# A change to a kernel

A Trainium2 kernel in raw Bass. Each change is traced through the code before it is run; then its result is given, and at the end why.

## The inputs

The reference program's inputs, by name, type and shape:

~~~text
x: float32 [64, 128, 160]
ctx_2048: float32 [64, 77, 256]
fside_S_0: float32 [128]
L0_xattn_a1_wq: float32 [160, 1280]
L0_xattn_a1_wk: float32 [160, 1280]
L0_xattn_a1_wv: float32 [160, 1280]
L0_xattn_a1_wo: float32 [1280, 160]
L0_xattn_a1_bo: float32 [160]
L0_xattn_a2_wq: float32 [160, 1280]
L0_xattn_a2_wk: float32 [256, 1280]
L0_xattn_a2_wv: float32 [256, 1280]
L0_xattn_a2_wo: float32 [1280, 160]
L0_xattn_a2_bo: float32 [160]
L0_xattn_ff_w1: float32 [160, 1280]
L0_xattn_ff_b1: float32 [1280]
L0_xattn_ff_w2: float32 [640, 160]
L0_xattn_ff_b2: float32 [160]
L0_xattn_ln1_g: float32 [160]
L0_xattn_ln1_b: float32 [160]
L0_xattn_ln2_g: float32 [160]
L0_xattn_ln2_b: float32 [160]
L0_xattn_ln3_g: float32 [160]
L0_xattn_ln3_b: float32 [160]
L1_xattn_W_q: float32 [160, 160]
L1_xattn_W_k: float32 [256, 160]
L1_xattn_W_v: float32 [256, 160]
L1_xattn_W_k_ip: float32 [256, 160]
L1_xattn_W_v_ip: float32 [256, 160]
L1_xattn_W_out: float32 [160, 160]
L1_xattn_b_out: float32 [160]
~~~

## The kernel

This version passes the check below. Parts that the changes do not touch are left out, as marked.

~~~python
import concourse.bass as bass
from concourse import mybir
from contextlib import ExitStack
def xattn_program(nc: bass.Bass, D, out: bass.AP):
    fp32 = mybir.dt.float32
    f32r = mybir.dt.float32r
    ALU = mybir.AluOpType
    ACT = mybir.ActivationFunctionType
    AX = mybir.AxisListType.X
    x_dram, ctx_dram = D["x"], D["ctx_2048"]
    B, N, C = x_dram.shape
    T, E = ctx_dram.shape[1:]
    H, DH = 20, 64
    INNER = H * DH
    FF = 4 * C
    GB = 4
    GROUPS = B // GB
    NP = H // 2
    HB = GB // 2
    HT = HB * 128
    U0 = NP * 2
    M = C - 128
    NIP = 4
    TT = T - NIP
    TS = T + NIP + 1
    D1 = C // H
    GS = TT + NIP + 1
    GV = GS + 2 * D1
# ... lines 29 to 33 left out
    NL0 = 2 * U0
    F = FF // 128
    L1_SLOT = [0, 1, 2, 3, 5, 7, 9, 11, 13, 15, 18, 21, 24, 27, 30, 33, 38, 41, 44, 47]
    FIRST, LAST = -1, 73
    UNIT = {}
    for s in range(60):
        UNIT[s] = NL0 + L1_SLOT.index(s) if s in L1_SLOT else s - sum(x < s for x in L1_SLOT)
    SLOT = {n: s for s, n in UNIT.items()}
    NORM_SLOT = {(0, 0): 1, (0, 1): 8, (1, 0): SLOT[9] + 7, (1, 1): SLOT[19] + 7, (2, 0): SLOT[29] + 7,
                 (3, 0): 63, (2, 1): SLOT[39] + 7, (3, 1): 70}
    NORMS = list(NORM_SLOT)
    REAL_NORMS = [kh for kh in NORMS if kh[0] < 3]
    FF_SLOT = [58, 59, 60, 61, 62] + [68, 68, 68, 69, 69]
    DOWN_SLOT = [63, 70]
    Q1_SLOT = [65, 72]
    PREP_SLOT = [24, 28]
    VIP_SLOT = 62
    K1_SLOT = {0: 71, 1: 15}
    CTX1_SLOT = {0: 64, 1: 65, 2: 14, 3: 23}
    TAIL_SLOT = [SLOT[NL0 + W1 * b + W1 - 1] + 5 for b in range(GB)]
    ctx = ExitStack()
    with ctx:
        def sb(name, shape, dt=fp32):
            return ctx.enter_context(nc.sbuf_tensor(name, shape, dt))
        def split_weights(name, n):
            return (sb(name + "_hi", [128, n], f32r), sb(name + "_lo", [128, n], f32r),
                    sb(name + "_rem", [128, n], f32r))
# ... lines 61 to 67 left out
        w_2 = sb("w_2", [128, FF // 128, C])
# ... lines 69 to 71 left out
        w_kip = sb("w_kip", [128, 2, C])
        w_vip = sb("w_vip", [128, 2, C])
        w_out = sb("w_out", [128, C])
        w_out_rem = sb("w_out_rem", [128, C])
        ln_g = sb("ln_g", [128, 3, C])
        ln_b = sb("ln_b", [128, 3, C])
        bias = sb("bias", [128, 4, C])
        b_1 = sb("b_1", [128, 2 * FF // 128])
        fside = sb("fside", [128, 1])
        ident = sb("ident", [128, 128])
        is_ip = sb("is_ip", [TS, 1])
        not_ip = sb("not_ip", [TS, 1])
        head_of_row = sb("head_of_row", [128, 4])
        own_head = sb("own_head", [H * NIP, H, D1])
        pick = sb("pick", [GB * NIP, GB, H * NIP])
        p_half = sb("p_half", [128, H])
        p_mhalf = sb("p_mhalf", [128, GB])
        xres = sb("xres", [128, GB, C])
        x1 = sb("x1", [128, GB, C])
        cin = sb("cin", [TS, HB, E])
        cT = sb("cT", [128, 2, 2, GB * TS], f32r)
        cipT = sb("cipT", [128, 2, GB * NIP])
        cst = sb("cst", [TS, 4, HB])
# ... lines 95 to 101 left out
        qk = sb("qk", [128, 2, 3, HT])
        v_sb = sb("v_sb", [128, 2, HB, 4, DH + 1])
        SE = sb("SE", [128, 3, 512])
        PTs = sb("PTs", [128, 2, 512])
        work = sb("work", [128, 1024])
        ON = work[:, 0:512].rearrange("p (i n) -> p i n", i=2)
        OTs = work[:, 512:1024].rearrange("p (i n) -> p i n", i=2)
        WOs = sb("WOs", [128, 2, HB, C])
        mx = sb("mx", [128, 2, 4])
        rs = sb("rs", [128, 2, 4])
        hT = sb("hT", [128, F, HT])
        gl = sb("gl", [128, 2, HT])
        q1T = sb("q1T", [128, 2, 2, HT])
        vip_sb = sb("vip_sb", [GB * NIP, C])
        vbd_sb = sb("vbd_sb", [H * NIP, 2, H, D1])
# ... lines 117 to 121 left out
        o1 = sb("o1", [128, 2, H, D1])
        sem4 = sb("sem4", [128, 2, H, NIP])
        ipTs = sb("ipTs", [H * NIP, 128])
        own16 = r20[:, 0, 0:16]
        gl_flat = gl[:, :, :].rearrange("p a n -> p (a n)")
        o1T, o1b = gl_flat[:, 0:256], gl_flat[:, 256:256 + C]
        kbd = hT[:, :, :].rearrange("p a n -> p (a n)")[:, 0:2 * HB * 4 * T]\
            .rearrange("p (r b h t) -> p r b h t", r=2, b=HB, h=4)
        csq = nx[0:TS, 0, :]
        gs = lt[:, :, :].rearrange("p b c -> p (b c)")[:, 0:4 * TT].rearrange("p (i t) -> p i t", i=4)
        PG = [ctx.enter_context(nc.psum_tensor(f"PG{i}", [128, 512], fp32)) for i in range(2)]
        PS = [ctx.enter_context(nc.psum_tensor(f"PS{i}", [128, 512], fp32)) for i in range(2)]
        PT = ctx.enter_context(nc.psum_tensor("PT", [128, 512], fp32))
        PV = ctx.enter_context(nc.psum_tensor("PV", [128, 512], fp32))
        PO = ctx.enter_context(nc.psum_tensor("PO", [128, 512], fp32))
        PW = ctx.enter_context(nc.psum_tensor("PW", [128, 512], fp32))
        def sem(name):
            return ctx.enter_context(nc.semaphore(name))
# ... lines 140 to 144 left out
        SPLITS = []
        for name, tiles in (("L0_xattn_a1_wq", w_q[0]), ("L0_xattn_a1_wk", w_k0), ("L0_xattn_a1_wv", w_v0),
                            ("L0_xattn_a2_wq", w_q[1]), ("L0_xattn_ff_w1", w_1), ("L1_xattn_W_q", w_q1)):
# ... lines 148 to 152 left out
            n = D[name].shape[1]
            for c in range(2):
                SPLITS.append(([(D[name][128 * c:128 * c + 128, :], 0, 128)], tile[:, c, 0, :], tile[:, c, 1, :], n))
        stage = [hT[:, :, :].rearrange("p a b -> p (a b)"), qk[:, :, :, :].rearrange("p a i b -> p (a i b)")]
        PLAIN = []
        for a, w in enumerate(("L0_xattn_a1_wo", "L0_xattn_a2_wo")):
            PLAIN.append((w_o[a][:, :, :], D[w].rearrange("(p k) n -> k p n", k=128)))
        PLAIN.append((w_2[:, :, :], D["L0_xattn_ff_w2"].rearrange("(p k) n -> k p n", k=128)))
        for w, t in (("L1_xattn_W_k_ip", w_kip), ("L1_xattn_W_v_ip", w_vip)):
            PLAIN.append((t[:, :, :], D[w].rearrange("(c k) n -> k c n", k=128)))
        PLAIN.append((w_out[:, :], D["L1_xattn_W_out"][0:128, :]))
        PLAIN.append((w_out_rem[96:128, :], D["L1_xattn_W_out"][128:C, :]))
        for k in range(3):
            PLAIN.append((ln_g[:, k, :], D[f"L0_xattn_ln{k + 1}_g"].partition_broadcast(128)))
            PLAIN.append((ln_b[:, k, :], D[f"L0_xattn_ln{k + 1}_b"].partition_broadcast(128)))
# ... lines 168 to 171 left out
        with nc.Block() as block:
            @block.sync
            def _(sp):
                count = [0, 0]
                for i, (parts, _, _, n) in enumerate(SPLITS):
                    if i >= 2:
                        sp.wait_ge(stage_used, i - 1)
                    for src, p0, p1 in parts:
                        sp.dma_start(stage[i % 2][p0:p1, 0:n], src).then_inc(stage_in[i % 2], 16)
            @block.scalar
            def _(act):
                for dst, src in PLAIN:
                    act.dma_start(dst, src, allow_slow_non_contiguous=True).then_inc(plain_in, 16)
                act.wait_ge(plain_in, 16 * len(PLAIN))
# ... lines 186 to 207 left out
            def _(pool):
                g = nc.gpsimd
                steps = [0]
                def done(ins):
                    steps[0] += 1
                    ins.then_inc(setup_pool, 1)
                    pool.wait_ge(setup_pool, steps[0])
# ... lines 215 to 229 left out
                done(g.tensor_tensor(head_of_row[:, :], own16[:, 0:4], own16[:, 4:8], ALU.add))
                done(g.tensor_tensor(head_of_row[:, :], head_of_row[:, :], own16[:, 8:12], ALU.add))
                done(g.tensor_tensor(head_of_row[:, :], head_of_row[:, :], own16[:, 12:16], ALU.add))
                done(g.memset(own_head[:, :, :], 1.0))
                done(g.affine_select(out=own_head[:, :, :], in_=own_head[:, :, :], compare_op=ALU.is_ge, fill=0.0,
                                     base=0, pattern=[[-NIP, H], [0, D1]], channel_multiplier=1))
                done(g.affine_select(out=own_head[:, :, :], in_=own_head[:, :, :], compare_op=ALU.is_ge, fill=0.0,
                                     base=NIP - 1, pattern=[[NIP, H], [0, D1]], channel_multiplier=-1))
                pk = pick[:, :, :].rearrange("p b (h n) -> p b h n", n=NIP)
                done(g.memset(pick[:, :, :], 0.0))
                done(g.affine_select(out=pk, in_=pk, compare_op=ALU.not_equal, fill=1.0, base=0,
                                     pattern=[[-NIP, GB], [0, H], [-1, NIP]], channel_multiplier=1))
        names = ["x_in", "c_in", "out_done0", "out_done1", "job_full",
                 "ln_stats", "ln_t", "rstd_done", "nx_done", "nT_act", "nT_dve", "bias_added",
                 "c_sq", "c_pow", "c_dve", "cT_act", "cT_dve",
                 "qk_done", "v_done",
# ... lines 246 to 251 left out
        S = {n: sem(n) for n in names}
        nums = sorted(x.num for x in S.values())
        assert nums == list(range(nums[0], nums[0] + len(nums)))
        def group_step(has_l0, has_l1, x_in, c_in, y_out):
            def unit_at(s):
                n = UNIT.get(s)
                return n if n is not None and (has_l0 if n < NL0 else has_l1) else None
            def l0_unit(s):
                n = unit_at(s)
                return n if n is not None and n < NL0 else None
            def norms_at(s):
                return [kh for kh in NORMS if has_l0 and NORM_SLOT[kh] == s]
            def preps_at(s):
                return [h for h in range(2) if has_l0 and PREP_SLOT[h] == s]
            PLACE = {unit_at(s): sum(unit_at(t) is not None for t in range(s)) for s in UNIT}
            def early_jobs(s):
                jobs = [("xT",) + kh for kh in norms_at(s - 1)]
                for b in range(GB):
                    for d, kind in ((2, "ipT"), (3, "ip"), (4, "oT1"), (5, "y")):
                        if has_l1 and s == TAIL_SLOT[b] + d:
                            jobs.append((kind, b))
                return jobs
            def mid_jobs(s):
                n = l0_unit(s + 2)
                return [("qk", n)] if n is not None else []
            def late_jobs(s):
                n = l0_unit(s - 1)
                jobs = [("v", n // 2)] if n is not None and n % 2 == 0 else []
                jobs += [("cT", h) for h in preps_at(s - 1)]
                for h in range(2):
                    if has_l0:
                        jobs += [("ff", i) for i in range(F * h, F * h + F) if FF_SLOT[i] == s]
                        if s == DOWN_SLOT[h]:
                            jobs.append(("down", h))
                        if s == Q1_SLOT[h]:
                            jobs.append(("q1", h))
                    if s == K1_SLOT[h] and (has_l1 if h else has_l0):
# ... lines 289 to 293 left out
            JOBS = [j for s in range(FIRST, LAST) for j in early_jobs(s) + mid_jobs(s) + late_jobs(s)]
            JOB = {name: n for n, name in enumerate(JOBS)}
            def nth(name):
                return sum(j[0] == name[0] for j in JOBS[:JOB[name] + 1])
            def read_out(name):
                last_read = {"xT": "nT_dve", "qk": "qk_done", "v": "v_done", "cT": "cT_dve", "ff": "h_done",
                             "down": "down_added", "q1": "q1_done", "k1": "kbd_done", "vip": "vip_done",
                             "ctx1": "gv_done", "ipT": "ipT_done", "ip": "o1_done", "oT1": "o1T_done", "y": "y_done"}
                return S[last_read[name[0]]], nth(name)
            def bank(name):
                return PG[JOB[name] % 2]
            with nc.Block() as block:
                def wait_gv_used(engine, b):
                    if has_l1:
                        engine.wait_ge(S["pv_done"], PLACE[NL0 + W1 * ((b + 2) % GB) + W1 - 1] + 1)
                @block.sync
                def _(sp):
                    def load_context(h):
                        for rows, t0, t1 in ((slice(0, T), 0, T), (slice(T, T + NIP), TT, T)):
                            sp.dma_start(cin[rows, :, :], c_in[HB * h:HB * h + HB, t0:t1, :].rearrange("b t e -> t b e"))\
                                .then_inc(S["c_in"], 16)
                    def store(b):
                        sp.wait_ge(S["y_done"], b + 1)
                        sp.dma_start(y_out[b], x1[:, b, :]).then_inc(S[f"out_done{b // HB}"], 16)
                    if has_l0:
                        sp.dma_start(xres[:, :, :], x_in.rearrange("b n c -> n b c")).then_inc(S["x_in"], 16)
                        load_context(0)
                    if has_l1:
                        store(0)
                    if has_l0:
                        sp.wait_ge(S["job_full"], JOB[("cT", 0)] + 1)
                        load_context(1)
                    if has_l1:
                        for b in range(1, GB):
                            store(b)
                        for h in range(2):
                            sp.wait_ge(S[f"out_done{h}"], 16 * HB)
                @block.tensor
                def _(pe):
# ... lines 333 to 335 left out
                    def rows160(ps, w, c0, h):
                        mm(ps, w[0][:, c0:c0 + 128], nT[:, h, 0, :], start=True, stop=False)
                        mm(ps, w[1][:, c0:c0 + 128], nT[:, h, 0, :], start=False, stop=False)
                        mm(ps, w[0][:, c0:c0 + 128], nT[:, h, 2, :], start=False, stop=False)
                        return mm(ps, w[2][:, c0:c0 + 128], nT[:, h, 1, :], start=False, stop=True)
                    def rows160_out(ps, w, c0, n, h, b):
                        t = slice(128 * b, 128 * b + 128)
                        mm(ps, nT[:, h, 0, t], w[0][:, c0:c0 + n], start=True, stop=False)
                        mm(ps, nT[:, h, 0, t], w[1][:, c0:c0 + n], start=False, stop=False)
                        mm(ps, nT[:, h, 2, t], w[0][:, c0:c0 + n], start=False, stop=False)
                        return mm(ps, nT[:, h, 1, t], w[2][:, c0:c0 + n], start=False, stop=True)
                    def ctx_cols(ps, w, c0, h):
                        for c in range(2):
                            for i, (hw, hc) in enumerate(SPLIT3):
                                last = mm(ps, w[:, c, hw, c0:c0 + 128], cT[:, c, hc, HB * TS * h:HB * TS * (h + 1)],
                                          start=(c == 0 and i == 0), stop=(c == 1 and i == 2))
                        return last
                    def ctx_rows(ps, w, c0, n, b, rows):
                        for c in range(2):
                            for i, (hw, hc) in enumerate(SPLIT3):
                                last = mm(ps, cT[:, c, hc, TS * b:TS * b + rows], w[:, c, hw, c0:c0 + n],
                                          start=(c == 0 and i == 0), stop=(c == 1 and i == 2))
                        return last
                    def job(name):
# ... lines 360 to 399 left out
                            rows160(ps[:, 0:HT], w_1, FF + 128 * t, h)
                            last = rows160(ps[:, HT:2 * HT], w_1, 128 * t, h)
                        elif kind == "down":
                            pe.wait_ge(S["h_done"], F * (i + 1))
                            for b in range(HB):
                                for t in range(F):
                                    last = mm(ps[:, C * b:C * b + C], hT[:, t, 128 * b:128 * b + 128], w_2[:, t, :],
                                              start=(t == 0), stop=(t == F - 1))
                        elif kind == "q1":
                            wait_nT(3, i)
                            for r in range(2):
# ... lines 411 to 422 left out
                        elif kind == "ctx1":
# ... lines 424 to 428 left out
                            if i < HB:
                                pe.wait_ge(S["vip_done"], 1)
                            last = mm(ps[0:H * NIP, TS + C:TS + 2 * C], pick[:, i, :], vip_sb[:, :], start=True, stop=True)
                        elif kind == "ipT":
                            pe.wait_ge(S["mask_done"], i + 1)
                            last = tr(ps[0:H * NIP, 0:128], sip[:, i % 2, :, :].rearrange("p h n -> p (h n)"), ident[:, :])
                        elif kind == "ip":
                            pe.wait_ge(S["ipT_done"], i + 1)
                            last = mm(ps[:, 0:C], ipTs[:, :], vbd_sb[:, i % 2, :, :].rearrange("p h d -> p (h d)"),
                                      start=True, stop=True)
                        elif kind == "oT1":
                            pe.wait_ge(S["o1_done"], i + 1)
                            tr(ps[:, 0:128], o1b[:, 0:128], ident[:, :])
                            last = tr(ps[:, 128:256], o1b[:, M:C], ident[:, :])
                        elif kind == "y":
                            pe.wait_ge(S["o1T_done"], i + 1)
                            mm(ps[:, 0:C], o1T[:, 0:128], w_out[:, :], start=True, stop=False)
                            last = mm(ps[:, 0:C], o1T[96:128, 128:256], w_out_rem[96:128, :], start=False, stop=True)
                        last.then_inc(S["job_full"], 1)
                    def wait_nT(k, h):
                        pe.wait_ge(S["nT_act"], NORMS.index((k, h)) + 1)
                        pe.wait_ge(S["nT_dve"], NORMS.index((k, h)) + 1)
                    def scores(n):
                        place = PLACE[n]
                        if place >= 2:
                            pe.wait_ge(S["sub_done"], place - 1)
                        ps = PS[place % 2]
                        if n < NL0:
                            J, kstep = (N, 128) if n < U0 else (T, TS)
                            pe.wait_ge(S["qk_done"], n + 1)
                            for i in range(4):
                                b, k = i // 2, qk[:, n % 2, 1 + i % 2, :]
# ... lines 461 to 472 left out
                    def probs_transposed(n):
                        place = PLACE[n]
                        pe.wait_ge(S["exp_done"], place + 1)
                        if place >= 1:
                            pe.wait_ge(S["pts_done"], place)
                        for i in range(4):
                            J = K0[n // U0] if n < NL0 else TT
                            last = tr(PT[0:J, 128 * i:128 * i + 128], SE[:, place % 3, J * i:J * i + J], ident[:, :])
                        last.then_inc(S["pt_done"], 1)
                    def probs_v(n):
# ... lines 483 to 486 left out
                        if n < NL0:
                            pe.wait_ge(S["v_done"], n // 2 + 1)
                            J = K0[n // U0]
# ... lines 490 to 504 left out
                    def out_transposed(n):
                        pe.wait_ge(S["on_done"], PLACE[n] + 1)
                        if n >= 1:
                            pe.wait_ge(S["ots_done"], n)
                        for b in range(HB):
                            last = tr(PO[:, 128 * b:128 * b + 128], ON[:, n % 2, 128 * b:128 * b + 128], ident[:, :])
                        last.then_inc(S["ot_done"], 1)
                    def out_projected(n):
                        pe.wait_ge(S["ots_done"], n + 1)
                        if n >= 1:
                            pe.wait_ge(S["wos_done"], n)
                        for b in range(HB):
                            last = mm(PW[:, C * b:C * b + C], OTs[:, n % 2, 128 * b:128 * b + 128],
                                      w_o[n // U0][:, n % NP, :], start=True, stop=True)
                        last.then_inc(S["wo_done"], 1)
# ... lines 520 to 537 left out
                def _(act):
                    a_ = nc.scalar.activation
                    def take(name):
                        act.wait_ge(S["job_full"], JOB[name] + 1)
                        return bank(name)
                    def job(name):
                        kind, i = name[0], name[-1]
                        if kind == "cT":
                            w = HB * TS
                            a_(cT[:, :, 0, w * i:w * i + w], take(name)[:, 0:2 * w].rearrange("p (c n) -> p c n", c=2),
                               ACT.Copy).then_inc(S["cT_act"], 1)
                        elif kind == "xT":
                            a_(nT[:, i, 0:2, :].rearrange("p r n -> p (r n)"), take(name)[:, :], ACT.Copy)\
# ... lines 551 to 558 left out
                        elif kind == "ff":
                            h, t = i // F, i % F
                            ps = take(name)
                            if i >= 2:
                                act.wait_ge(S["h_done"], i - 1)
                            a_(gl[:, i % 2, :], ps[:, 0:HT], ACT.Gelu, bias=b_1[:, F + t:F + t + 1])\
                                .then_inc(S["gelu_done"], 1)
                        elif kind == "q1":
                            a_(q1T[:, i, :, :].rearrange("p r n -> p (r n)"), take(name)[:, :], ACT.Copy)\
                                .then_inc(S["q1_done"], 1)
                        elif kind == "ctx1":
                            ps = take(name)
                            wait_gv_used(act, i)
                            a_(gv[:, i % 2, :, D1:D1 + TT], ps[0:TT, 0:TT].unsqueeze(1).to_broadcast([TT, NP, TT]), ACT.Copy)
                            a_(gv[:, i % 2, :, D1 + TT:D1 + T],
                               ps[0:TT, T:T + NIP].unsqueeze(1).to_broadcast([TT, NP, NIP]), ACT.Copy)\
                                .then_inc(S["gram_done"], 1)
                        elif kind == "ipT":
                            a_(ipTs[:, :], take(name)[0:H * NIP, 0:128], ACT.Copy).then_inc(S["ipT_done"], 1)
                        elif kind == "oT1":
                            a_(o1T, take(name)[:, 0:256], ACT.Copy).then_inc(S["o1T_done"], 1)
                    def wo_out(n):
                        act.wait_ge(S["wo_done"], n + 1)
                        if n >= 2:
                            act.wait_ge(S["x_done"], n - 1)
                        a_(WOs[:, n % 2, :, :].rearrange("p b c -> p (b c)"), PW[:, 0:HB * C], ACT.Copy)\
                            .then_inc(S["wos_done"], 1)
                    def pt_out(n):
                        place = PLACE[n]
                        act.wait_ge(S["pt_done"], place + 1)
                        if place >= 2:
                            act.wait_ge(S["pv_done"], place - 1)
                        J = K0[n // U0] if n < NL0 else TT
                        a_(PTs[0:J, place % 2, :], PT[0:J, :], ACT.Copy).then_inc(S["pts_done"], 1)
                    def ot_out(n):
                        act.wait_ge(S["ot_done"], n + 1)
                        if n >= 2:
                            act.wait_ge(S["wo_done"], n - 1)
                        a_(OTs[:, n % 2, :], PO[:, 0:HT], ACT.Copy).then_inc(S["ots_done"], 1)
                    def exp(n):
                        act.wait_ge(S["sub_done"], PLACE[n] + 1)
                        J, scale = (K0[n // U0], SCALE0) if n < NL0 else (TT, SCALE1)
                        e = SE[:, PLACE[n] % 3, 0:4 * J]
                        a_(e, e, ACT.Exp, scale=scale).then_inc(S["exp_done"], 1)
                    def context_squares(h):
                        act.wait_ge(S["c_in"], 32 * (h + 1))
                        if h:
                            act.wait_ge(S["c_dve"], HB * h)
                        for b in range(HB):
                            if b + h:
                                act.wait_ge(S["c_sq"], HB * h + b)
                            a_(csq, cin[:, b, :], ACT.Square, accum_out=cst[:, 0, b:b + 1]).then_inc(S["c_sq"], 1)
# ... lines 611 to 633 left out
                def _(dve):
                    v = nc.vector
                    chain = [0]
                    def then(ins):
                        chain[0] += 1
                        ins.then_inc(S["d_chain"], 1)
                        dve.wait_ge(S["d_chain"], chain[0])
                    def take(name):
                        dve.wait_ge(S["job_full"], JOB[name] + 1)
                        return bank(name)
                    def norm_stats(k, h):
                        if k == 0:
                            dve.wait_ge(S["x_in"], 16)
                        else:
                            dve.wait_ge(S["x_done"], U0 * (k - 1) + NP * (h + 1))
                        x = xres[:, HB * h:HB * h + HB, :]
                        for b in range(HB):
                            last = v.bn_stats(st6[:, b, :], x[:, b, :])
                        then(last)
                        for b in range(HB):
                            last = v.bn_aggr(mv[:, b, :], st6[:, b, :])
                        last.then_inc(S["ln_stats"], 1)
# ... lines 656 to 671 left out
                                                          ALU.mult, ALU.add)
                        last.then_inc(S["nx_done"], 1)
                    def l1_input(h):
                        dve.wait_ge(S["down_added"], h + 1)
                        x = x1[:, HB * h:HB * h + HB, :]
                        v.tensor_copy(nx[:, :, 0:128], x[:, :, 0:128])
                        for b in range(HB):
                            last = v.tensor_copy(nx[:, b, 128:256].rearrange("p (r m) -> p r m", m=M),
                                                 x[:, b, 128:C].unsqueeze(1).to_broadcast([128, 4, M]))
                        last.then_inc(S["nx_done"], 1)
                    def context_scale(h):
                        dve.wait_ge(S["c_pow"], h + 1)
                        then(v.tensor_scalar(cst[:, 2, :], cst[:, 1, :], EPS_L2, None, ALU.max))
                        then(v.reciprocal(cst[:, 3, :], cst[:, 2, :]))
                        then(v.tensor_scalar(cst[:, 2, :], cst[:, 3, :], is_ip[:, 0:1], not_ip[:, 0:1], ALU.mult, ALU.add))
                        for b in range(HB):
                            v.tensor_scalar(cin[:, b, :], cin[:, b, :], cst[:, 2, b:b + 1], None, ALU.mult)\
                                .then_inc(S["c_dve"], 1)
                    def job(name):
# ... lines 691 to 702 left out
                        elif kind == "xT":
                            ps = take(name)
                            dve.wait_ge(S["nT_act"], NORMS.index(name[1:]) + 1)
                            v.tensor_tensor(nT[:, i, 2, :], ps[:, 0:HT], nT[:, i, 0, :].bitcast(fp32), ALU.subtract)
                            v.tensor_tensor(nT[64:128, i, 1, :], ps[64:128, HT:2 * HT], nT[64:128, i, 1, :].bitcast(fp32),
# ... lines 708 to 712 left out
                        elif kind == "ff":
                            h, t = i // F, i % F
                            ps = take(name)
                            dve.wait_ge(S["gelu_done"], i + 1)
                            v.scalar_tensor_tensor(hT[:, t, :], ps[:, HT:2 * HT], b_1[:, t:t + 1], gl[:, i % 2, :],
                                                   ALU.add, ALU.mult).then_inc(S["h_done"], 1)
                        elif kind == "down":
                            ps = take(name)
                            dve.wait_ge(S["bias_added"], NORMS.index((2, i)) + 1)
                            if has_l1:
                                dve.wait_ge(S[f"out_done{i}"], 16 * HB)
                            v.tensor_tensor(x1[:, HB * i:HB * i + HB, :], ps[:, 0:HB * C].rearrange("p (b c) -> p b c", c=C),
                                            xres[:, HB * i:HB * i + HB, :], ALU.add)\
                                .then_inc(S["down_added"], 1)
                        elif kind == "k1":
                            ps, kw, iw = take(name), HB * TS, HB * NIP
                            for r in range(2):
# ... lines 730 to 740 left out
                        elif kind == "vip":
                            v.tensor_copy(vip_sb[:, :], take(name)[0:GB * NIP, 0:C]).then_inc(S["vip_done"], 1)
                        elif kind == "ctx1":
                            ps = take(name)
                            dve.wait_ge(S["gram_done"], nth(name))
                            wait_gv_used(dve, i)
                            for h in range(2):
                                v.tensor_copy(gv[:, i % 2, :, (D1 + GS) * h:(D1 + GS) * h + D1],
                                              ps[0:TT, TS:TS + C].rearrange("p (q h d) -> p q h d", h=2, d=D1)[:, :, h, :])
                            v.tensor_tensor(vbd_sb[:, i % 2, :, :],
                                            ps[0:H * NIP, TS + C:TS + 2 * C].rearrange("p (h d) -> p h d", d=D1),
                                            own_head[:, :, :], ALU.mult).then_inc(S["gv_done"], 1)
                        elif kind == "ip":
                            v.tensor_tensor(o1b, take(name)[:, 0:C], o1[:, i % 2, :, :].rearrange("p h d -> p (h d)"),
                                            ALU.add).then_inc(S["o1_done"], 1)
                        elif kind == "y":
                            v.tensor_tensor(x1[:, i, :], take(name)[:, 0:C], x1[:, i, :], ALU.add).then_inc(S["y_done"], 1)
                    def softmax_in(n):
                        place = PLACE[n]
                        dve.wait_ge(S["s_done"], place + 1)
                        J, step = (K0[n // U0],) * 2 if n < NL0 else (TT, T)
                        e = SE[:, place % 3, 0:4 * J]
                        sc = PS[place % 2][:, 0:4 * step].rearrange("p (i j) -> p i j", j=step)
                        v.tensor_reduce(mx[:, place % 2, :], sc[:, :, 0:J], AX, ALU.max).then_inc(S["mx_done"], 1)
                        dve.wait_ge(S["mx_done"], place + 1)
                        if place >= 3:
                            dve.wait_ge(S["pt_done"], place - 2)
                        last = v.tensor_tensor(e.rearrange("p (i j) -> p i j", j=J), sc[:, :, 0:J],
                                               mx[:, place % 2, :].unsqueeze(2).to_broadcast([128, 4, J]), ALU.subtract)
                        if n >= NL0:
                            b, w = (n - NL0) // W1, (n - NL0) % W1
                            last = v.tensor_copy(sip[:, b % 2, 4 * w:4 * w + 4, :], sc[:, :, TT:T])
                        last.then_inc(S["sub_done"], 1)
# ... lines 774 to 802 left out
                    def image_scores(b):
                        k, e = b % 2, sip[:, b % 2, :, :]
                        dve.wait_ge(S["n20_done"], b + 1)
                        then(v.tensor_tensor(r20[:, 1, :], r20[:, 0, :], rr[:, k, :], ALU.mult))
                        then(v.tensor_scalar(r20[:, 2, :], r20[:, 1, :], EPS_L2, None, ALU.max))
                        then(v.reciprocal(r20[:, 3, :], r20[:, 2, :]))
                        then(v.scalar_tensor_tensor(sem4[:, k, :, :], sem4[:, k, :, :], SEM_SCALE,
                                                    r20[:, 3, :].unsqueeze(2).to_broadcast([128, H, NIP]), ALU.mult, ALU.mult))
                        then(v.scalar_tensor_tensor(e, e, SCALE1, sem4[:, k, :, :], ALU.mult, ALU.add))
                        then(v.tensor_reduce(r20[:, 1, :], e, AX, ALU.max))
                        v.tensor_tensor(e, e, r20[:, 1, :].unsqueeze(2).to_broadcast([128, H, NIP]), ALU.subtract)\
                            .then_inc(S["sip_done"], 1)
                    def image_probs(b):
                        e = sip[:, b % 2, :, :]
                        dve.wait_ge(S["sipe_done"], b + 1)
                        then(v.tensor_reduce(r20[:, 2, :], e, AX, ALU.add))
                        then(v.reciprocal(r20[:, 3, :], r20[:, 2, :]))
                        then(v.tensor_scalar(r20[:, 2, :], r20[:, 3, :], fside[:, 0:1], None, ALU.mult))
                        v.tensor_tensor(e, e, r20[:, 2, :].unsqueeze(2).to_broadcast([128, H, NIP]), ALU.mult)\
                            .then_inc(S["mask_done"], 1)
# ... lines 823 to 853 left out
                    def then(ins):
                        own[0] += 1
                        ins.then_inc(S["pool_own"], 1)
                        pool.wait_ge(S["pool_own"], own[0])
                    def rstd_of(k, h):
                        pool.wait_ge(S["ln_stats"], REAL_NORMS.index((k, h)) + 1)
                        then(g.tensor_scalar(vp[:, :].unsqueeze(2), mv[:, :, 1:2], EPS_LN, None, ALU.add))
                        g.tensor_tensor(rstd[:, :], vp[:, :], p_mhalf[:, 0:HB], ALU.pow).then_inc(S["rstd_done"], 1)
                    def add_bias(k, h):
                        x = xres[:, HB * h:HB * h + HB, :]
                        if k < 3:
                            pool.wait_ge(S["ln_t"], REAL_NORMS.index((k, h)) + 1)
                        else:
                            x = x1[:, HB * h:HB * h + HB, :]
                            pool.wait_ge(S["nx_done"], NORMS.index((k, h)) + 1)
                        g.tensor_tensor(x, x, bias[:, k, :].unsqueeze(1).to_broadcast([128, HB, C]), ALU.add)\
                            .then_inc(S["bias_added"], 1)
                    def add_out(n):
                        a, h = n // U0, n // NP % 2
                        pool.wait_ge(S["wos_done"], n + 1)
                        if n % NP == 0:
                            pool.wait_ge(S["bias_added"], NORMS.index((a, h)) + 1)
                        if n >= 1:
                            pool.wait_ge(S["x_done"], n)
                        x = xres[:, HB * h:HB * h + HB, :]
                        g.tensor_tensor(x, x, WOs[:, n % 2, :, :], ALU.add).then_inc(S["x_done"], 1)
# ... lines 880 to 900 left out
_INS = ['x', 'ctx_2048', 'fside_S_0',
# ... lines 902 to 907 left out
def kernel(**inputs):
# ... lines 909 to 914 left out
    for name in _INS:
        a = _np.ascontiguousarray(inputs[name])
        arrays[f"in_{name}_dram"] = a
        aps[name] = nc.dram_tensor(f"in_{name}_dram", a.shape, _mybir.dt.from_np(a.dtype), kind="ExternalInput").ap()
    out = nc.dram_tensor("out_dram", inputs["x"].shape, _mybir.dt.float32, kind="ExternalOutput").ap()
# ... lines 920 to 923 left out
~~~

## The check

Each version is built for the chip and then run in the instruction-level simulator with its race detector on. The run must end, and the outputs must be finite and agree with the reference within bounds. A version can fail by a data race, a semaphore race, a deadlock, NaN or inf, wrong values, a read of memory that it has not written, or a refusal by the build. The simulator fills memory that was never written with NaN and refuses most reads of bytes that still belong to an earlier tile.

## Change 1, to the kernel above

~~~diff
--- before.py
+++ after.py
@@ -34,22 +34,19 @@
     NL0 = 2 * U0
     F = FF // 128
     L1_SLOT = [0, 1, 2, 3, 5, 7, 9, 11, 13, 15, 18, 21, 24, 27, 30, 33, 38, 41, 44, 47]
-    FIRST, LAST = -1, 73
+    FIRST, LAST = -1, 66
     UNIT = {}
     for s in range(60):
         UNIT[s] = NL0 + L1_SLOT.index(s) if s in L1_SLOT else s - sum(x < s for x in L1_SLOT)
     SLOT = {n: s for s, n in UNIT.items()}
-    NORM_SLOT = {(0, 0): 1, (0, 1): 8, (1, 0): SLOT[9] + 7, (1, 1): SLOT[19] + 7, (2, 0): SLOT[29] + 7,
-                 (3, 0): 63, (2, 1): SLOT[39] + 7, (3, 1): 70}
-    NORMS = list(NORM_SLOT)
-    REAL_NORMS = [kh for kh in NORMS if kh[0] < 3]
-    FF_SLOT = [58, 59, 60, 61, 62] + [68, 68, 68, 69, 69]
-    DOWN_SLOT = [63, 70]
-    Q1_SLOT = [65, 72]
+    NORM_SLOT = {(0, 0): 1, (2, 1): 2, (3, 1): 9, (0, 1): 13, (1, 0): SLOT[9] + 7, (1, 1): SLOT[19] + 7,
+                 (2, 0): SLOT[29] + 7, (3, 0): 63}
+    FF_SLOT = [60, 60, 61, 61, 62] + [4, 4, 6, 6, 8]
+    Q1_SLOT = [65, 11]
     PREP_SLOT = [24, 28]
     VIP_SLOT = 62
-    K1_SLOT = {0: 71, 1: 15}
-    CTX1_SLOT = {0: 64, 1: 65, 2: 14, 3: 23}
+    K1_SLOT = {0: 60, 1: 15}
+    CTX1_SLOT = {0: 63, 1: 64, 2: 14, 3: 23}
     TAIL_SLOT = [SLOT[NL0 + W1 * b + W1 - 1] + 5 for b in range(GB)]
     ctx = ExitStack()
     with ctx:
@@ -72,7 +69,7 @@
         w_kip = sb("w_kip", [128, 2, C])
         w_vip = sb("w_vip", [128, 2, C])
         w_out = sb("w_out", [128, C])
-        w_out_rem = sb("w_out_rem", [128, C])
+        small = sb("small", [128, C])
         ln_g = sb("ln_g", [128, 3, C])
         ln_b = sb("ln_b", [128, 3, C])
         bias = sb("bias", [128, 4, C])
@@ -82,13 +79,14 @@
         is_ip = sb("is_ip", [TS, 1])
         not_ip = sb("not_ip", [TS, 1])
         head_of_row = sb("head_of_row", [128, 4])
-        own_head = sb("own_head", [H * NIP, H, D1])
+        own_head = small[0:H * NIP, :].rearrange("p (h d) -> p h d", d=D1)
         pick = sb("pick", [GB * NIP, GB, H * NIP])
         p_half = sb("p_half", [128, H])
         p_mhalf = sb("p_mhalf", [128, GB])
         xres = sb("xres", [128, GB, C])
         x1 = sb("x1", [128, GB, C])
-        cin = sb("cin", [TS, HB, E])
+        shared = sb("shared", [128, HB, E])
+        cin, gl = shared[0:TS, :, :], shared[:, :, :]
         cT = sb("cT", [128, 2, 2, GB * TS], f32r)
         cipT = sb("cipT", [128, 2, GB * NIP])
         cst = sb("cst", [TS, 4, HB])
@@ -109,8 +107,8 @@
         WOs = sb("WOs", [128, 2, HB, C])
         mx = sb("mx", [128, 2, 4])
         rs = sb("rs", [128, 2, 4])
-        hT = sb("hT", [128, F, HT])
-        gl = sb("gl", [128, 2, HT])
+        hT = sb("hT", [128, 2, HT])
+        kbd = sb("kbd", [128, 2, HB, 4, T])
         q1T = sb("q1T", [128, 2, 2, HT])
         vip_sb = sb("vip_sb", [GB * NIP, C])
         vbd_sb = sb("vbd_sb", [H * NIP, 2, H, D1])
@@ -122,11 +120,8 @@
         o1 = sb("o1", [128, 2, H, D1])
         sem4 = sb("sem4", [128, 2, H, NIP])
         ipTs = sb("ipTs", [H * NIP, 128])
+        o1T = sb("o1T", [128, 256])
         own16 = r20[:, 0, 0:16]
-        gl_flat = gl[:, :, :].rearrange("p a n -> p (a n)")
-        o1T, o1b = gl_flat[:, 0:256], gl_flat[:, 256:256 + C]
-        kbd = hT[:, :, :].rearrange("p a n -> p (a n)")[:, 0:2 * HB * 4 * T]\
-            .rearrange("p (r b h t) -> p r b h t", r=2, b=HB, h=4)
         csq = nx[0:TS, 0, :]
         gs = lt[:, :, :].rearrange("p b c -> p (b c)")[:, 0:4 * TT].rearrange("p (i t) -> p i t", i=4)
         PG = [ctx.enter_context(nc.psum_tensor(f"PG{i}", [128, 512], fp32)) for i in range(2)]
@@ -153,7 +148,7 @@
             n = D[name].shape[1]
             for c in range(2):
                 SPLITS.append(([(D[name][128 * c:128 * c + 128, :], 0, 128)], tile[:, c, 0, :], tile[:, c, 1, :], n))
-        stage = [hT[:, :, :].rearrange("p a b -> p (a b)"), qk[:, :, :, :].rearrange("p a i b -> p (a i b)")]
+        stage = [SE[:, :, :].rearrange("p a b -> p (a b)"), qk[:, :, :, :].rearrange("p a i b -> p (a i b)")]
         PLAIN = []
         for a, w in enumerate(("L0_xattn_a1_wo", "L0_xattn_a2_wo")):
             PLAIN.append((w_o[a][:, :, :], D[w].rearrange("(p k) n -> k p n", k=128)))
@@ -161,7 +156,7 @@
         for w, t in (("L1_xattn_W_k_ip", w_kip), ("L1_xattn_W_v_ip", w_vip)):
             PLAIN.append((t[:, :, :], D[w].rearrange("(c k) n -> k c n", k=128)))
         PLAIN.append((w_out[:, :], D["L1_xattn_W_out"][0:128, :]))
-        PLAIN.append((w_out_rem[96:128, :], D["L1_xattn_W_out"][128:C, :]))
+        PLAIN.append((small[96:128, :], D["L1_xattn_W_out"][128:C, :]))
         for k in range(3):
             PLAIN.append((ln_g[:, k, :], D[f"L0_xattn_ln{k + 1}_g"].partition_broadcast(128)))
             PLAIN.append((ln_b[:, k, :], D[f"L0_xattn_ln{k + 1}_b"].partition_broadcast(128)))
@@ -230,10 +225,10 @@
                 done(g.tensor_tensor(head_of_row[:, :], own16[:, 0:4], own16[:, 4:8], ALU.add))
                 done(g.tensor_tensor(head_of_row[:, :], head_of_row[:, :], own16[:, 8:12], ALU.add))
                 done(g.tensor_tensor(head_of_row[:, :], head_of_row[:, :], own16[:, 12:16], ALU.add))
-                done(g.memset(own_head[:, :, :], 1.0))
-                done(g.affine_select(out=own_head[:, :, :], in_=own_head[:, :, :], compare_op=ALU.is_ge, fill=0.0,
+                done(g.memset(own_head, 1.0))
+                done(g.affine_select(out=own_head, in_=own_head, compare_op=ALU.is_ge, fill=0.0,
                                      base=0, pattern=[[-NIP, H], [0, D1]], channel_multiplier=1))
-                done(g.affine_select(out=own_head[:, :, :], in_=own_head[:, :, :], compare_op=ALU.is_ge, fill=0.0,
+                done(g.affine_select(out=own_head, in_=own_head, compare_op=ALU.is_ge, fill=0.0,
                                      base=NIP - 1, pattern=[[NIP, H], [0, D1]], channel_multiplier=-1))
                 pk = pick[:, :, :].rearrange("p b (h n) -> p b h n", n=NIP)
                 done(g.memset(pick[:, :, :], 0.0))
@@ -259,8 +254,12 @@
             def l0_unit(s):
                 n = unit_at(s)
                 return n if n is not None and n < NL0 else None
+            def late_half(k, h):
+                return k >= 2 and h == 1
+            NORMS = [kh for kh in NORM_SLOT if (has_l1 if late_half(*kh) else has_l0)]
+            REAL_NORMS = [kh for kh in NORMS if kh[0] < 3]
             def norms_at(s):
-                return [kh for kh in NORMS if has_l0 and NORM_SLOT[kh] == s]
+                return [kh for kh in NORMS if NORM_SLOT[kh] == s]
             def preps_at(s):
                 return [h for h in range(2) if has_l0 and PREP_SLOT[h] == s]
             PLACE = {unit_at(s): sum(unit_at(t) is not None for t in range(s)) for s in UNIT}
@@ -279,10 +278,10 @@
                 jobs = [("v", n // 2)] if n is not None and n % 2 == 0 else []
                 jobs += [("cT", h) for h in preps_at(s - 1)]
                 for h in range(2):
-                    if has_l0:
-                        jobs += [("ff", i) for i in range(F * h, F * h + F) if FF_SLOT[i] == s]
-                        if s == DOWN_SLOT[h]:
-                            jobs.append(("down", h))
+                    if has_l1 if h else has_l0:
+                        tiles = range(F * h, F * h + F)
+                        jobs += [("down", i) for i in tiles if FF_SLOT[i] + 1 == s]
+                        jobs += [("ff", i) for i in tiles if FF_SLOT[i] == s]
                         if s == Q1_SLOT[h]:
                             jobs.append(("q1", h))
                     if s == K1_SLOT[h] and (has_l1 if h else has_l0):
@@ -315,8 +314,14 @@
                     def store(b):
                         sp.wait_ge(S["y_done"], b + 1)
                         sp.dma_start(y_out[b], x1[:, b, :]).then_inc(S[f"out_done{b // HB}"], 16)
+                    def load_x(h):
+                        sp.dma_start(xres[:, HB * h:HB * h + HB, :], x_in[HB * h:HB * h + HB].rearrange("b n c -> n b c"))\
+                            .then_inc(S["x_in"], 16)
                     if has_l0:
-                        sp.dma_start(xres[:, :, :], x_in.rearrange("b n c -> n b c")).then_inc(S["x_in"], 16)
+                        load_x(0)
+                        if has_l1:
+                            sp.wait_ge(S["down_added"], F)
+                        load_x(1)
                         load_context(0)
                     if has_l1:
                         store(0)
@@ -400,11 +405,10 @@
                             rows160(ps[:, 0:HT], w_1, FF + 128 * t, h)
                             last = rows160(ps[:, HT:2 * HT], w_1, 128 * t, h)
                         elif kind == "down":
-                            pe.wait_ge(S["h_done"], F * (i + 1))
+                            pe.wait_ge(S["h_done"], nth(("ff", i)))
                             for b in range(HB):
-                                for t in range(F):
-                                    last = mm(ps[:, C * b:C * b + C], hT[:, t, 128 * b:128 * b + 128], w_2[:, t, :],
-                                              start=(t == 0), stop=(t == F - 1))
+                                last = mm(ps[:, C * b:C * b + C], hT[:, i % F % 2, 128 * b:128 * b + 128], w_2[:, i % F, :],
+                                          start=True, stop=True)
                         elif kind == "q1":
                             wait_nT(3, i)
                             for r in range(2):
@@ -438,12 +442,13 @@
                                       start=True, stop=True)
                         elif kind == "oT1":
                             pe.wait_ge(S["o1_done"], i + 1)
-                            tr(ps[:, 0:128], o1b[:, 0:128], ident[:, :])
-                            last = tr(ps[:, 128:256], o1b[:, M:C], ident[:, :])
+                            o = o1[:, i % 2, :, :].rearrange("p h d -> p (h d)")
+                            tr(ps[:, 0:128], o[:, 0:128], ident[:, :])
+                            last = tr(ps[:, 128:256], o[:, M:C], ident[:, :])
                         elif kind == "y":
                             pe.wait_ge(S["o1T_done"], i + 1)
                             mm(ps[:, 0:C], o1T[:, 0:128], w_out[:, :], start=True, stop=False)
-                            last = mm(ps[:, 0:C], o1T[96:128, 128:256], w_out_rem[96:128, :], start=False, stop=True)
+                            last = mm(ps[:, 0:C], o1T[96:128, 128:256], small[96:128, :], start=False, stop=True)
                         last.then_inc(S["job_full"], 1)
                     def wait_nT(k, h):
                         pe.wait_ge(S["nT_act"], NORMS.index((k, h)) + 1)
@@ -559,9 +564,9 @@
                         elif kind == "ff":
                             h, t = i // F, i % F
                             ps = take(name)
-                            if i >= 2:
-                                act.wait_ge(S["h_done"], i - 1)
-                            a_(gl[:, i % 2, :], ps[:, 0:HT], ACT.Gelu, bias=b_1[:, F + t:F + t + 1])\
+                            if nth(name) > 2:
+                                act.wait_ge(S["h_done"], nth(name) - 2)
+                            a_(gl[:, t % 2, :], ps[:, 0:HT], ACT.Gelu, bias=b_1[:, F + t:F + t + 1])\
                                 .then_inc(S["gelu_done"], 1)
                         elif kind == "q1":
                             a_(q1T[:, i, :, :].rearrange("p r n -> p (r n)"), take(name)[:, :], ACT.Copy)\
@@ -576,7 +581,7 @@
                         elif kind == "ipT":
                             a_(ipTs[:, :], take(name)[0:H * NIP, 0:128], ACT.Copy).then_inc(S["ipT_done"], 1)
                         elif kind == "oT1":
-                            a_(o1T, take(name)[:, 0:256], ACT.Copy).then_inc(S["o1T_done"], 1)
+                            a_(o1T[:, :], take(name)[:, 0:256], ACT.Copy).then_inc(S["o1T_done"], 1)
                     def wo_out(n):
                         act.wait_ge(S["wo_done"], n + 1)
                         if n >= 2:
@@ -643,8 +648,8 @@
                         return bank(name)
                     def norm_stats(k, h):
                         if k == 0:
-                            dve.wait_ge(S["x_in"], 16)
-                        else:
+                            dve.wait_ge(S["x_in"], 16 * (h + 1))
+                        elif not late_half(k, h):
                             dve.wait_ge(S["x_done"], U0 * (k - 1) + NP * (h + 1))
                         x = xres[:, HB * h:HB * h + HB, :]
                         for b in range(HB):
@@ -672,7 +677,7 @@
                                                           ALU.mult, ALU.add)
                         last.then_inc(S["nx_done"], 1)
                     def l1_input(h):
-                        dve.wait_ge(S["down_added"], h + 1)
+                        dve.wait_ge(S["down_added"], nth(("down", F * h + F - 1)))
                         x = x1[:, HB * h:HB * h + HB, :]
                         v.tensor_copy(nx[:, :, 0:128], x[:, :, 0:128])
                         for b in range(HB):
@@ -713,17 +718,21 @@
                         elif kind == "ff":
                             h, t = i // F, i % F
                             ps = take(name)
-                            dve.wait_ge(S["gelu_done"], i + 1)
-                            v.scalar_tensor_tensor(hT[:, t, :], ps[:, HT:2 * HT], b_1[:, t:t + 1], gl[:, i % 2, :],
+                            dve.wait_ge(S["gelu_done"], nth(name))
+                            v.scalar_tensor_tensor(hT[:, t % 2, :], ps[:, HT:2 * HT], b_1[:, t:t + 1], gl[:, t % 2, :],
                                                    ALU.add, ALU.mult).then_inc(S["h_done"], 1)
                         elif kind == "down":
+                            h, t = i // F, i % F
                             ps = take(name)
-                            dve.wait_ge(S["bias_added"], NORMS.index((2, i)) + 1)
-                            if has_l1:
-                                dve.wait_ge(S[f"out_done{i}"], 16 * HB)
-                            v.tensor_tensor(x1[:, HB * i:HB * i + HB, :], ps[:, 0:HB * C].rearrange("p (b c) -> p b c", c=C),
-                                            xres[:, HB * i:HB * i + HB, :], ALU.add)\
-                                .then_inc(S["down_added"], 1)
+                            if t == 0:
+                                dve.wait_ge(S["bias_added"], NORMS.index((2, h)) + 1)
+                                if has_l1 and h == 0:
+                                    dve.wait_ge(S["out_done0"], 16 * HB)
+                            else:
+                                dve.wait_ge(S["down_added"], nth(name) - 1)
+                            x = (x1 if t else xres)[:, HB * h:HB * h + HB, :]
+                            v.tensor_tensor(x1[:, HB * h:HB * h + HB, :], ps[:, 0:HB * C].rearrange("p (b c) -> p b c", c=C),
+                                            x, ALU.add).then_inc(S["down_added"], 1)
                         elif kind == "k1":
                             ps, kw, iw = take(name), HB * TS, HB * NIP
                             for r in range(2):
@@ -749,11 +758,13 @@
                                               ps[0:TT, TS:TS + C].rearrange("p (q h d) -> p q h d", h=2, d=D1)[:, :, h, :])
                             v.tensor_tensor(vbd_sb[:, i % 2, :, :],
                                             ps[0:H * NIP, TS + C:TS + 2 * C].rearrange("p (h d) -> p h d", d=D1),
-                                            own_head[:, :, :], ALU.mult).then_inc(S["gv_done"], 1)
+                                            own_head, ALU.mult).then_inc(S["gv_done"], 1)
                         elif kind == "ip":
-                            v.tensor_tensor(o1b, take(name)[:, 0:C], o1[:, i % 2, :, :].rearrange("p h d -> p (h d)"),
-                                            ALU.add).then_inc(S["o1_done"], 1)
+                            o = o1[:, i % 2, :, :].rearrange("p h d -> p (h d)")
+                            v.tensor_tensor(o, take(name)[:, 0:C], o, ALU.add).then_inc(S["o1_done"], 1)
                         elif kind == "y":
+                            if i % HB == 0 and late_half(3, i // HB):
+                                dve.wait_ge(S["bias_added"], NORMS.index((3, 1)) + 1)
                             v.tensor_tensor(x1[:, i, :], take(name)[:, 0:C], x1[:, i, :], ALU.add).then_inc(S["y_done"], 1)
                     def softmax_in(n):
                         place = PLACE[n]
~~~

### Trace

1. The diff in order.
 - Schedule: `LAST` 73→66. Norms (2,1) and (3,1) move to slots 2 and 9, (0,1) to 13. New FF, Q1, K1 and CTX1 slots; `DOWN_SLOT` goes.
 - `small` holds `own_head` (rows 0:80) and the output remainder (rows 96:128).
 - `shared` holds `cin` and `gl`.
 - `hT` shrinks to 2 slots; `kbd` and `o1T` get their own tensors; `o1b` goes; `stage[0]` moves to `SE`.
 - `NORMS` is built per step; "down" becomes one job per tile.
 - `load_x` splits the x load into two DMAs, both on `x_in`.
 - PE, ACT and DVE counts for ff, down, ip, oT1 and y follow these.

2. Slots. F = 5, NP = 10, U0 = 20. The L0 units take the slots outside `L1_SLOT`: unit 0 at 4, 9 at 20, 19 at 35, 29 at 49, 39 at 59. Norm slots are 1, 2, 9, 13, 27, 42, 56, 63, so the dict order is the slot order and `NORMS.index(...)+1` agrees with the xT job order. In a step without L1, the late pair is filtered out of both `NORMS` and `REAL_NORMS`. Is the x update of unit 39 emitted before slot 66? The per-slot loops are left out, so this stays open.

3. `small`. The memset and both `affine_select`s write rows 0:80. The DMA `PLAIN.append((small[96:128, :], ...))` writes rows 96:128. H·D1 = 160 = C, so the view is exact. The reader `small[96:128, :]` pairs with `o1T[96:128, 128:256]` on the same partitions. The row ranges are disjoint, so this closes.

4. `shared`. ff tiles of half 1 run at slots 4, 4, 6, 6, 8 and write `gl`. Can the context DMA overwrite it early? SP runs `sp.wait_ge(S["down_added"], F)` before `load_context(0)`. With L1 present the first five downs are 5..9, and each down follows its h_done, so every `gl` read is over. At slot 60 `gl` is written again; the last `cin` reader is the cT job at slot 29, earlier in PE order, and ACT waits for the ff job's `job_full`. Row T+NIP of `cin` is not loaded by either DMA and now carries Gelu values into later groups. They are finite, and `scores` takes J = T keys of each batch at `kstep` = TS, which skips that column, so it is likely padding in the printed readers.

5. `gl` reuse count. `nth(name) - 2` suits t = 2, 3, 4. At the change of half, the sixth ff has t = 0 and waits only for h_done 4, while the fifth (t = 4) also used `gl[:, 0, :]`. Is that read unordered? The fifth h_done precedes down 9, then down_added = 5, then the context DMA, then ACT's own `act.wait_ge(S["c_in"], ...)`. The chain orders it.

6. `hT` with two slots. Slot 60: ff 0, 1. Slot 61: down 0, 1, then ff 2, 3. Slot 62: down 2, 3, then ff 4. Slot 63: down 4. DVE takes down 0 (`job_full`) before ff 2 rewrites `hT[:, 0, :]`. Half 1 repeats the pattern at 4..9. PE waits `h_done >= nth(("ff", i))`, and ff and down keep the same order, so the counts match.

7. Down accumulation. t = 0 reads `xres` and later tiles read `x1`, each after `down_added >= nth - 1`. For tile 5, `bias_added` of (2,1) is index 1, count 2. `l1_input(1)` waits 5; `l1_input(0)` waits 10, or 5 in a step without L1. `x1[2:4]` was stored in the previous step, whose SP waited both `out_done` semaphores, so dropping that wait for h = 1 loses nothing.

8. `o1` in place. PE now reads `o1[:, b % 2]` at oT1, slots 14 and 24 for b = 0, 1. The next writers, batches 2 and 3, have their first units at slots 18 and 33. DVE performs y(0) at 15 and y(1) at 25, and these depend on `o1T_done` and so on the transposes. A write from unit 18 or later follows on the same engine. `o1T` is rewritten only after a later PE `job_full`. Closed.

9. `kbd` and the moved jobs. k1(0) at 60 follows the last L1 scores at slot 47. vip at 62 precedes ctx1 at 63 and 64, which wait `vip_done`. `gv` reuse keeps `wait_gv_used`. The last y is at slot 57, before any of this.

10. Norms one slot apart. xT(0,0) is an early job at slot 2, and norm (2,1) also starts at slot 2. Does `nx` get rewritten while PE still transposes it? The writer is in norm_out, partly left out, so nothing rests on this.

11. `x_in`. Formerly one DMA gave 16 and every k = 0 norm waited 16. Now each call of
 `sp.dma_start(xres[:, HB * h:HB * h + HB, :], ...).then_inc(S["x_in"], 16)`
 adds 16, and DVE runs `dve.wait_ge(S["x_in"], 16 * (h + 1))`: 16 for half 0, 32 for half 1.
 With L1 present, `load_x(1)` is issued after down_added reaches 5. DVE passed its wait for 16 at slot 1, before its downs at 5..9. The two DMAs are therefore separated.
 A step with L0 and no L1, which the guards provide for and which the first group needs, skips the wait: `if has_l1: sp.wait_ge(S["down_added"], F)`. SP then issues `load_x(0)` and `load_x(1)` back to back on one semaphore.

12. Does the wait for 16 then mean half 0 has landed? Both transfers span 128 partitions, so each posts sixteen separate +1s from 16 engines. The Trainium skill's DMA page ("DMA: Bandwidth & Descriptors") states that two DMAs in flight sharing a semaphore can satisfy a wait before the first has fully landed, because the second's early engine completions fill the count, and that one issuing queue does not give FIFO completion. Ten increments of half 0 plus six of half 1 make 16 while `bn_stats` reads unfilled parts of `xres[:, 0:2, :]`. No line between the two calls closes this.

13. Is the pattern elsewhere in the passing code? `c_in` has two DMAs, but the wait is for the full 32, and `load_context(1)` comes after `job_full` of cT(0). `out_done0` and `out_done1` are separate and waited at their full 32. `plain_in` is waited at its total. Only `x_in` has a partial wait with two DMAs outstanding.

14. Weighing. The buffer merges and counts close on printed lines; the `nx` neighbour and `LAST` rest on left-out lines. The `x_in` wait for 16 in the first step can be met by increments of either DMA, and it is the first wait DVE meets for x. The forecast is a semaphore race there. What could still let it pass is a detector that treats one queue's DMAs as finishing in order.

Verdict before the run: it fails with a semaphore race (chance of passing: 22 in 100).

### Result

The version failed with a semaphore race.

~~~text
SemaphoreRace: DVE (I-2817) waits for semaphore $106 x_in >= 16, which can be met by SP (I-282) (incremented it to 16) and also by SP (I-283) (incremented it to 32): on hardware the wait may pass after either.
~~~

## Trying a fix

Steps 11 and 12 found this fault. I-2817 is the DVE's `x_in >= 16`; I-282 and I-283 are likely `load_x(0)` and `load_x(1)`, back to back without L1. The second load must start only after the first's 16 increments, so SP waits between them.

~~~diff
--- before.py
+++ after.py
@@ -320,4 +320,5 @@
                     if has_l0:
                         load_x(0)
+                        sp.wait_ge(S["x_in"], 16)
                         if has_l1:
                             sp.wait_ge(S["down_added"], F)
~~~

The increments of `load_x(1)` now come after SP has seen the 16 of `load_x(0)`, so only the first load can meet the DVE's wait for 16. No count changes, and SP waits only for a DMA already issued, so no deadlock arises. The wait for 32 still counts both loads. What remains is a fault that the first one hid, such as reuse of `nx` between close norms or the earlier `LAST`, on left-out lines. Chance of passing: 77 in 100.

The patched version passed the check.

The pass confirms that SP's wait between the two x loads removes the race; the patched version was not run on a chip. It cures the fault and gives up their overlap in a step without L1, where `load_context(0)` is also issued later. With L1 the wait adds nothing to `down_added >= F`, so an `else` on `if has_l1:` would do too. The feared reuse of `nx` and the earlier `LAST` rested on left-out lines and caused no failure in this run.

## Why change 1 failed

A wait for one transfer's full count says that this transfer has landed only if no other can supply part of that count. Increments of the other are safe when they are ordered after the wait, or after the increments that it counted. The first part of this comes from the Trainium skill's DMA page, which warns of two DMAs in flight on one semaphore. By that page a chip could read data that has not landed; no chip run is shown. Before the change a single x DMA and one threshold protected these lines.

The trace in hindsight. The forecast was right; steps 11 and 12 decided it.

Step 5 holds for a step with both parts. The gap in ACT's direct wait is real, since five tiles per half make `t % 2` repeat across the halves, and "The chain orders it" is true of `gl`; the step does not treat `hT`.

Step 6 is incomplete there: it checks slots 60 to 63 and 4 to 9, not the change from tile 9 to tile 0. DVE takes down 9, which follows PE's read of `hT[:, 0, :]`, before it rewrites that slot for tile 0, so `hT` is covered too. The patch leaves this indexing alone.

In step 8 "unit 18" should read slot 18, and the lines of `unit_out` that write `o1` are left out. Step 13 does not treat `stage_in`, whose waits are left out, so its "Only `x_in`" is shown for the printed waits alone. Steps 2 and 10 rested on left-out lines; the patched version passed in the simulator without a report on them.

To carry over. When one DMA is split into several on the same semaphore, check every step variant, including those whose guard drops the wait between them, for a wait on a partial count while two are in flight.
